# A change to a kernel

A Trainium2 kernel in raw Bass. Each change is traced through the code before it is run; then its result is given, and at the end why.

## The inputs

The reference program's inputs, by name, type and shape:

~~~text
x: float32 [8, 100, 256]
ctx_2048: float32 [8, 1444, 256]
mask_BxSxS2_ff0: float32 [8, 100, 1444]
mask_BxS2_bk0: bool [8, 1444]
L0_xattn_decay: float32 []
L0_xattn_W_in: float32 [256, 256]
L0_xattn_b_in: float32 [256]
L0_xattn_W_out: float32 [256, 256]
L0_xattn_b_out: float32 [256]
L0_xattn_gamma: float32 [256]
L0_xattn_beta: float32 [256]
L0_ffn_gate_weight: float32 [16, 256]
L0_ffn_gate_up_weights: float32 [16, 352, 256]
L0_ffn_down_weights: float32 [16, 256, 176]
L0_ffn_shared_gate_up: float32 [704, 256]
L0_ffn_shared_down: float32 [256, 352]
L1_ffn_gate_weight: float32 [8, 256]
L1_ffn_gate_lora_A: float32 [16, 256]
L1_ffn_gate_lora_B: float32 [8, 16]
L1_ffn_gate_up_proj: float32 [8, 256, 256]
L1_ffn_down_proj: float32 [8, 128, 256]
L1_ffn_gup_lora_A: float32 [8, 16, 256]
L1_ffn_gup_lora_B: float32 [8, 256, 16]
L1_ffn_down_lora_A: float32 [8, 16, 128]
L1_ffn_down_lora_B: float32 [8, 256, 16]
L2_xattn_Wq: float32 [256, 256]
L2_xattn_bq: float32 [256]
L2_xattn_Wk: float32 [256, 256]
L2_xattn_bk: float32 [256]
L2_xattn_Wv: float32 [256, 256]
L2_xattn_bv: float32 [256]
L2_ffn_gate_weight: float32 [32, 256]
L2_ffn_gate_up_proj: float32 [32, 192, 256]
L2_ffn_down_proj: float32 [32, 256, 96]
L2_ffn_similarity: float32 [32, 32]
L3_ffn_Wr: float32 [32, 256]
L3_ffn_U: float32 [32, 256, 16]
L3_ffn_V: float32 [32, 16, 256]
L3_ffn_attr: float32 [32, 32]
L3_ffn_Wa: float32 [1, 32]
~~~

## The kernel

This version passes the check below. Parts that the changes do not touch are left out, as marked.

~~~python
from contextlib import ExitStack
import numpy as np
import concourse.bass as bass
from concourse import mybir
F32 = mybir.dt.float32
F32R = mybir.dt.float32r
BF16 = mybir.dt.bfloat16
U32 = mybir.dt.uint32
U8 = mybir.dt.uint8
ACT = mybir.ActivationFunctionType
ALU = mybir.AluOpType
AX = mybir.AxisListType
B, Q, D, T = 8, 100, 256, 1444
TOK = B * Q
DM = D // 128
HT = TOK // 2
PAST = T - Q
HEADS, HD = 16, 16
SETS, GRP, PAD = 4, 4, 32
VW = HD + 1
LN_EPS = 1e-5
FAR = -1.0e30
FULL = PAST // 128
# ... lines 24 to 29 stand in the diff
class Ffn:
    chunks_before = 0
    def __init__(self, name, norm, experts, top, chunks, shared=0, gated=True):
        self.name, self.E, self.K, self.C, self.shared, self.gated = name, experts, top, chunks, shared, gated
        self.rep = 128 // experts
# ... lines 35 to 38 left out
        self.cols = DM * (2 if gated else 1) * 128
        self.head = 3 - chunks % 2
    def loop(self, eng, step):
        for c in range(self.head):
            step(c, c % 2)
        pairs = (self.C - 1 - self.head) // 2
# ... lines 45 to 48 left out
        step(self.C - 1, (self.C - 1) % 2)
FFN0 = Ffn("l0", "n2", 16, 4, 25, shared=3)
FFN1 = Ffn("l1", "n4", 8, 2, 8)
FFN2 = Ffn("l2", "n6", 32, 8, 24)
FFN3 = Ffn("l3", "n8", 32, 2, 4, gated=False)
# ... lines 54 to 70 left out
class Chain:
    def __init__(self, eng, sem):
        self.eng, self.sem, self.n, self.base = eng, sem, 0, 0
    def add(self, ins):
        ins.then_inc(self.sem, 1)
        self.n += 1
    def wait(self):
        self.eng.wait_ge(self.sem, self.base + self.n)
    def link(self, ins):
        self.add(ins)
        self.wait()
    def enter(self, i, first, per):
        self.base = (i - first) * per
# ... lines 84 to 88 left out
def build(nc, d, out):
    ctx = ExitStack()
    with ctx:
        def sb(name, shape, dt=F32):
            return ctx.enter_context(nc.sbuf_tensor("sb_" + name, shape, dt))
        sems = {}
        def sem(name):
            if name not in sems:
                sems[name] = ctx.enter_context(nc.semaphore(name))
            return sems[name]
# ... lines 99 to 104 stand in the diff
        yT = sb("yT", [128, DM, TOK])
        ident = sb("ident", [128, 128])
        flip = sb("flip", [128, 128])
        identb = sb("identb", [Q, Q], BF16)
# ... lines 109 to 115 left out
        WC = FFN0.cols + D
        wraw = [sb(f"wraw{i}", [128, WC]) for i in range(2)]
        sg = [sb(f"sg{i}", [128, HT]) for i in range(2)]
        hb = [sb(f"hb{i}", [128, HT]) for i in range(2)]
        gate = {0: sb("gate0", [128, DM, 16]), 1: sb("gate1", [128, DM, 8]),
                2: sb("gate2", [128, DM, 32]), 3: sb("gate3", [128, DM, 32])}
        awcol = sb("awcol", [128, 1])
        awmat = sb("awmat", [128, 128])
        simb = sb("simb", [128, 128])
        with ExitStack() as halves:
            def half(name, n):
                return halves.enter_context(nc.sbuf_tensor("sb_" + name, [128, n], F32R))
            whi = [half(f"whi{i}", WC) for i in range(2)]
            wlo = [half(f"wlo{i}", WC) for i in range(2)]
# ... lines 130 to 133 left out
        parts = nc.dram_tensor("parts", (3, B, D, T), BF16).ap()
        merged_w = nc.dram_tensor("merged_w", (FFN1.C, 128, WC), F32).ap()
        def ar(at, n, p=128):
            return arena[0:p, at:at + n]
# ... lines 138 to 174 stand in the diff
        rsum = ar(28530, B, Q)
        v8 = ar(28540, B * 8, Q).rearrange("p (b k) -> p b k", b=B)
        i8 = ar(28610, B * 8, Q).bitcast(U32).rearrange("p (b k) -> p b k", b=B)
# ... lines 178 to 184 left out
        first = ar(6440, B * 16, Q).rearrange("p (b j i) -> p b j i", b=B, j=4)
# ... lines 186 to 195 left out
        pr = [tl(1200 * i, 1200).rearrange("p (c q) -> p c q", c=NCH) for i in range(2)]
        qs = [tl(2400 + 800 * i, 800).bitcast(BF16).rearrange("p (h q) -> p h q", h=HEADS) for i in range(2)]
        xs = [tl(4000 + 768 * i, 768, Q).bitcast(BF16).rearrange("p (h t r) -> p h t r", h=HEADS, t=6) for i in range(2)]
        xr = tl(5536, D, Q).rearrange("p (h r) -> p h r", h=HEADS)
        nm = [tl(5792 + 8 * i, 8, Q).bitcast(BF16) for i in range(2)]
        ot = tl(5808, SETS * Q)
# ... lines 202 to 206 left out
        bias = [ar(11920 + T * i, T, Q) for i in range(2)]
        sc = ar(14808, T, Q)
        pb = [ar(16252, T, Q), ar(27000, T, Q)]
# ... lines 210 to 222 left out
        def v_load(eng, b):
            eng.dma_start(vnat[:, 0:FULL, :], d["ctx"][bass.ds(b, 1), 0:FULL * 128, :]
                          .rearrange("a (c p) d -> p (a c) d", p=128)).then_inc(sem("in_vnat"), 16)
            eng.dma_start(vnat[0:CA, FULL:NCH, :], d["ctx"][bass.ds(b, 1), FULL * 128:T, :]
# ... lines 227 to 236 left out
        def _(sp):
            def load(name, dst, src, **kw):
                sp.dma_start(dst, src, **kw).then_inc(sem(name), 16)
            load("in_x", x[:, :, :], d["x"].rearrange("b q d -> q b d"))
            load("in_const", ident[:, :], d["ident"])
# ... lines 242 to 247 stand in the diff
            load("in_l0w", bout_b, d["b_out"].partition_broadcast(Q))
            load("in_l0w", gam_b, d["gamma"].partition_broadcast(Q))
# ... lines 250 to 266 stand in the diff
            for e in range(8):
                s = slice(16 * e, 16 * e + 16)
                load("in_blk", bblk[s, :, :].rearrange("p c (g n) -> p c g n", g=2)[:, :, :, s],
                     d["gupB"][e].rearrange("r c g f -> r c g f"))
# ... lines 271 to 286 stand in the diff
                        sp.wait_ge(sem("ffn_wl"), 2 * f.base + 2 * c - 2)
                    sp.dma_start(wraw[k][:, 0:f.cols + D], w[bass.ds(c, 1), :, :].rearrange("a p n -> p (a n)"))\
                        .then_inc(sem(f"{f.name}_w{k}"), 16)
                f.loop(sp, step)
            ffn_loads(FFN0, d["l0_w"])
            sp.wait_ge(sem("l1_vfree"), 1)
            v_load(sp, 1)
            with sp.Fori(0, (B - 2) // 2) as i:
                for k in range(2):
                    b = i * 2 + (k + 2)
                    sp.wait_ge(sem("l1_vfree"), b)
                    sp.sem_inc(sem("sp_turns"), 1)
                    v_load(sp, b)
                    for s in range(SETS):
                        sp.wait_ge(sem("l1_sc"), b * (3 * HEADS) + 3 * GRP * (s + 1))
                        sp.sem_inc(sem("sp_turns"), 1)
                        stack_loads(sp, b, k, s)
            sp.wait_ge(sem("merged_out"), 32)
            ffn_loads(FFN1, merged_w)
            def key_loads(name, b, k, masked):
                sp.wait_ge(sem(name + "_sc"), b + 1)
                sp.sem_inc(sem("sp_turns"), 1)
                sp.dma_start(ctT[k][:, :, :], d["ctxT"][bass.ds(b, 1), :, :].rearrange("a (m p) k -> p (a m) k", p=128))\
                    .then_inc(sem(f"{name}_ink{k}"), 16)
                sp.wait_ge(sem(name + "_scfree"), b + 1)
                sp.sem_inc(sem("sp_turns"), 1)
                if masked:
                    sp.dma_start(bias[k], d["mask"][bass.ds(b, 1), :, :].rearrange("a q k -> q (a k)"))\
                        .then_inc(sem(f"{name}_inm{k}"), 16)
                else:
                    sp.dma_start(mk8[k], d["bkmask"][bass.ds(b, 1), :].rearrange("a k -> (a k)").partition_broadcast(Q))\
                        .then_inc(sem(f"{name}_inm{k}"), 16)
            def value_loads(name, b, k):
                sp.wait_ge(sem(name + "_o"), b + 1)
                sp.sem_inc(sem("sp_turns"), 1)
                sp.dma_start(vn2[k][:, 0:FULL, :], d["ctx"][bass.ds(b, 1), 0:FULL * 128, :]
                             .rearrange("a (c p) d -> p (a c) d", p=128)).then_inc(sem(f"{name}_inv{k}"), 16)
                at = FULL * 128
                for j, n in enumerate(CB):
                    sp.dma_start(vn2[k][0:n, FULL + j, :], d["ctx"][bass.ds(b, 1), at:at + n, :]
                                 .rearrange("a p d -> p (a d)")).then_inc(sem(f"{name}_inv{k}"), 16)
                    at += n
            def single_loads(name, masked):
                key_loads(name, 0, 0, masked)
                with sp.Fori(0, B // 2 - 1) as i:
# ... lines 332 to 338 left out
            sp.wait_ge(sem("w_ready"), w_count("l1r"))
            load("in_qkv", wqkv[:, :, :, :], d["wqkvT"].rearrange("w (m p) e -> p w m e", p=128))
            load("in_qkv", bqk[:, :, :], d["bqk"])
            load("in_qkv", bv_b, d["bv"].partition_broadcast(Q))
            single_loads("l2a", True)
            ffn_loads(FFN2, d["l2_w"])
            sp.wait_ge(sem("w_ready"), w_count("l2r"))
            single_loads("l3a", False)
            ffn_loads(FFN3, d["l3_w"])
            for j in range(4):
                sp.wait_ge(sem("l3_x"), j + 1)
                sp.dma_start(out[2 * j:2 * j + 2, :, :].rearrange("b q d -> q b d"), x[:, 2 * j:2 * j + 2, :])\
                    .then_inc(sem("out_done"), 16)
            sp.wait_ge(sem("out_done"), 64)
        @block.gpsimd
        def _(pool):
            ch = Chain(pool, sem("pool_own"))
            def wait_register(name, value):
                pool.wait_ge(sem(name), value)
                pool.sem_inc(sem("pool_turns"), 1)
            pool.memset(mhalf[:, :], -0.5).then_inc(sem("mhalf_set"), 1)
# ... lines 360 to 366 stand in the diff
            ch.link(pool.memset(farb[:, :], 0.0))
            pool.affine_select(out=farb[:, :], in_=farb[:, :], pattern=[[-1, Q]], compare_op=ALU.is_ge, fill=FAR,
                               base=0, channel_multiplier=1).then_inc(sem("far_ready"), 1)
            def norm(name):
                pool.wait_ge(sem("stat"), NORMS.index(name) + 1)
                ch.link(pool.tensor_scalar(rstd[:, :], mv[:, :, 1], LN_EPS, None, ALU.add))
# ... lines 373 to 375 left out
            def low_halves(f, n):
                for m in range(DM):
                    pool.wait_ge(sem("xhi"), DM * n + m + 1)
                    pool.tensor_tensor(xlo[:, m, :], xnT[:, m, :], xhi[:, m, :], ALU.subtract).then_inc(sem("xlo"), 1)
                def step(c, k):
                    for part, (a, z) in enumerate(((0, f.cols), (f.cols, f.cols + D))):
                        wait_register("ffn_wh", 2 * f.base + 2 * c + (part + 1))
                        pool.tensor_tensor(wlo[k][:, a:z], wraw[k][:, a:z], whi[k][:, a:z], ALU.subtract)\
                            .then_inc(sem("ffn_wl"), 1)
                f.loop(pool, step)
            def prepare_queries(b, k, step):
# ... lines 387 to 391 left out
                elif step == 1:
                    ins = pool.tensor_tensor(xr, src, xs[k][:, :, 0, :], ALU.subtract)
                elif step == 2:
                    ins = pool.tensor_copy(xs[k][:, :, 3:5, :], xr.unsqueeze(2).broadcast_to([Q, HEADS, 2, HD]))
                else:
                    ins = pool.tensor_tensor(xs[k][:, :, 5, :], xr, xs[k][:, :, 3, :], ALU.subtract)
                ins.then_inc(sem("l1_xs"), 1)
                wait_register("l1_xs", b * 4 + (step + 1))
            def copy_values(b, k, c):
# ... lines 401 to 407 left out
                if c == NCH - 1:
                    pool.wait_ge(sem("l1_vaug"), b * NCH + NCH)
                    pool.sem_inc(sem("l1_vfree"), 1)
            def masks(b, nk, k=None):
                for h in range(HEADS):
                    wait_register("l1_exp", (b * HEADS + h) * 4 + 8)
                    tail = pr[h % 2][0:CA, FULL:NCH, :]
                    pool.affine_select(out=tail, in_=tail, pattern=[[-CA, 2], [1, Q]], compare_op=ALU.is_ge, fill=0.0,
                                       base=PAST - FULL * 128, channel_multiplier=-1).then_inc(sem("l1_masked"), 1)
                    if nk is not None and h < NCH:
# ... lines 418 to 429 stand in the diff
                pool.wait_ge(sem("value_ones"), k + 1)
            norm("n3")
            pool.wait_ge(sem("xn"), xn_count("n3"))
# ... lines 433 to 445 left out
            low_halves(FFN1, 1)
# ... lines 447 to 451 left out
            with pool.Fori(0, B // 2) as i:
                b = i * 2
                stage_queries("l2a", yT, b, 0)
                stage_queries("l2a", yT, b + 1, 1)
# ... lines 456 to 458 left out
            pool.wait_ge(sem("xnT"), xnT_count("n7"))
            with pool.Fori(0, B // 2) as i:
                b = i * 2
                stage_queries("l3a", xnT, b, 0)
                stage_queries("l3a", xnT, b + 1, 1)
            norm("n8")
            low_halves(FFN3, 3)
        @block.scalar
        def _(act):
            ch = Chain(act, sem("act_own"))
# ... lines 469 to 485 stand in the diff
                        act.wait_ge(sem("tr"), tr_count(name, 4 * (j + 1)))
                        act.activation(dst[:, m, j * HT:(j + 1) * HT], ps[:, 2 * j + m, 0:HT], ACT.Copy)\
                            .then_inc(sem("xnT"), 1)
            def router(r, f):
                act.wait_ge(sem("r_shift"), ROUTERS.index(r) + 1)
                act.activation(rp[:, 0:B * f.E], rp[:, 0:B * f.E], ACT.Exp).then_inc(sem("r_exp"), 1)
                for j in range(2):
                    act.wait_ge(sem("r_wT"), ROUTERS.index(r) * B + 4 * (j + 1))
                    act.activation(Wb[:, j * HT:(j + 1) * HT], ps[:, 5 + j, 0:HT], ACT.Copy)\
                        .then_inc(sem("w_ready"), 1)
            def weights_high(f, c, k, part):
                a, z = ((0, f.cols), (f.cols, f.cols + D))[part]
                if part == 0:
                    act.wait_ge(sem(f"{f.name}_w{k}"), 16 * (c // 2 + 1) if isinstance(c, int) else c[1])
                c = c[0] if isinstance(c, tuple) else c
                if not isinstance(c, int) or c >= 2:
                    act.wait_ge(sem(f.name + ("_gu_done", "_down_done")[part]), 2 * c - 2)
                act.activation(whi[k][:, a:z], wraw[k][:, a:z], ACT.Copy).then_inc(sem("ffn_wh"), 1)
            def tokens_high(f):
                for m in range(DM):
                    act.wait_ge(sem("xnT"), xnT_count(f.norm))
                    act.activation(xhi[:, m, :], xnT[:, m, :], ACT.Copy).then_inc(sem("xhi"), 1)
                for part in range(2):
                    weights_high(f, 0, 0, part)
            def ffn(f):
                nm = f.name
                def high(c, hf):
# ... lines 513 to 515 left out
                    act.activation(hhi[hf][:, :], hb[hf][:, :], ACT.Copy).then_inc(sem("ffn_hh"), 1)
# ... lines 517 to 529 left out
                pairs = (f.C - 1 - f.head) // 2
# ... lines 531 to 534 left out
                        step(c + 1, 1 - f.head % 2, i * 16 + 16 * ((f.head + 2) // 2 + 1))
                step(f.C - 1, (f.C - 1) % 2, None)
                high(f.C - 1, 1)
                for m in range(DM):
# ... lines 539 to 544 stand in the diff
            act.wait_ge(sem("w_ready"), w_count("l0"))
            for n in range(3):
                act.wait_ge(sem(f"parts_out{n}"), 16 * ((DM * B + 2 - n) // 3))
            v_load(act, 0)
# ... lines 549 to 553 left out
            def query_copy(b, k, n):
                act.wait_ge(sem("l1_qtr"), b * 2 + (n + 1))
                act.activation(qs[k][0:96, 8 * n:8 * n + 8, :],
                               ps[0:96, 7, :].bitcast(BF16)[:, 0:8 * Q].rearrange("p (h q) -> p h q", h=8), ACT.Copy)\
                    .then_inc(sem("bank7"), 1)
            def max_copy(b, k, s):
                act.wait_ge(sem("l1_mtr"), b * SETS + (s + 1))
                act.activation(qs[k][96:97, GRP * s:GRP * s + GRP, :],
                               ps[96:97, 7, 0:GRP * Q].rearrange("p (h q) -> p h q", h=GRP), ACT.Copy).then_inc(sem("bank7"), 1)
            def sums_copies(b):
                act.wait_ge(sem("l1_pv"), b * HEADS + (HEADS + 2))
                for g in range(GRP):
                    act.activation(ot[32 * g:32 * g + VW, :], ps[32 * g:32 * g + VW, 6, 0:SETS * Q], ACT.Copy).then_inc(sem("l1_ot"), 1)
            def exps(b, h):
                n = b * HEADS + h
                act.wait_ge(sem("l1_pv"), n + 1)
                for j in range(3):
                    act.wait_ge(sem("l1_sc"), n * 3 + (j + 1 + 6 * HEADS))
                    for c0, c1, rows in (((0, 4, 128),), ((4, 8, 128),), ((8, 10, 128), (10, 12, CA)))[j]:
                        act.activation(pr[h % 2][0:rows, c0:c1, :],
                                       ps[0:rows, 3 + j, (c0 - 4 * j) * Q:(c1 - 4 * j) * Q].rearrange("p (c q) -> p c q", q=Q),
                                       ACT.Exp, scale=HD ** -0.5).then_inc(sem("l1_exp"), 1)
# ... lines 576 to 600 left out
            router("l1r", FFN1)
            ffn(FFN1)
            transposed("n5")
            def single(name):
                act.sem_inc(sem(name + "_pt"), 3)
                def body(b, k):
                    act.wait_ge(sem(name + "_max"), b + 1)
                    act.activation(pb[k], sc, ACT.Exp, bias=nmx, accum_out=ssum).then_inc(sem(name + "_exp"), 1)
                    for j in range(3):
                        act.wait_ge(sem(name + "_ptr"), b * 3 + (j + 1))
                        if j < 2:
                            act.activation(ptt[:, 4 * j:4 * j + 4, :],
                                           ps[:, 3 + j, 0:4 * Q].rearrange("p (c q) -> p c q", c=4), ACT.Copy)\
                                .then_inc(sem(name + "_pt"), 1)
                        else:
                            ch.add(act.activation(ptt[:, 8:10, :],
                                                  ps[:, 5, 0:2 * Q].rearrange("p (c q) -> p c q", c=2), ACT.Copy))
                            ch.add(act.activation(ptt[0:CB[0], 10, :], ps[0:CB[0], 5, 2 * Q:3 * Q], ACT.Copy))
                            act.activation(ptt[0:CB[1], 11, :], ps[0:CB[1], 5, 3 * Q:4 * Q], ACT.Copy)\
                                .then_inc(sem(name + "_pt"), 1)
                with act.Fori(0, B // 2) as i:
                    b = i * 2
                    ch.enter(i, 0, 4)
                    body(b, 0)
                    body(b + 1, 1)
                    ch.leave(B // 2, 4)
# ... lines 627 to 634 left out
            tokens_high(FFN3)
            router("l3r", FFN3)
            ffn(FFN3)
        @block.tensor
# ... lines 639 to 647 stand in the diff
                    pe.wait_ge(sem("merged"), 2 * (c - 1))
                k = 2 + 2 * (c % 2)
                for m in range(DM):
                    last = mm(ps[:, k, m * 256:m * 256 + 256], agup[:, m * 128:m * 128 + 128], bblk[:, c, :], True, True)
                last = mm(ps[:, k + 1, 0:D], adn[:, c, :], bdn, True, True)
                last.then_inc(sem("lora"), 1)
            for m in range(DM):
                last = mm(ps[:, 6, m * 8:m * 8 + 8], glA[:, m * 128:m * 128 + 128], glB, True, True)
            last.then_inc(sem("lora_gate"), 1)
            pe.wait_ge(sem("wkv_ready"), 1)
            pe.wait_ge(sem("in_l0w"), 96)
            for e in range(DM):
                for m in range(DM):
                    last = mm(ps[:, 7, e * B:(e + 1) * B], winT[:, m, e * 128:e * 128 + 128], wkv[:, m, :], m == 0, m == DM - 1)
            last.then_inc(sem("s1_done"), 1)
            pe.wait_ge(sem("s1_ready"), 2)
            for b in range(B):
                for m in range(DM):
                    last = mm(ps[0:Q, b // 2, (b % 2) * D:(b % 2) * D + D], s1r[:, m, b, :], woutT[:, m, :], m == 0, m == DM - 1)
            last.then_inc(sem("summed"), 1)
            def transposes(name):
                for b in range(B):
                    pe.wait_ge(sem("xn"), xn_count(name, b + 1))
                    for m in range(DM):
                        last = pe.transpose(ps[:, 2 * (b // 4) + m, (b % 4) * Q:(b % 4) * Q + Q],
                                            xn[:, b, m * 128:m * 128 + 128], ident[0:Q, 0:Q])
                    last.then_inc(sem("tr"), 1)
            def router(name, r, f, n):
                pe.wait_ge(sem("xnT"), xnT_count(name))
                for b in range(B):
                    for m in range(DM):
                        last = mm(ps[0:Q, 4, b * f.E:(b + 1) * f.E], xnT[:, m, b * Q:(b + 1) * Q], gate[n][:, m, :], m == 0, m == DM - 1)
                last.then_inc(sem("r_logits"), 1)
                if r == "l2r":
                    pe.wait_ge(sem("l2r_onehot"), 1)
                    for b in range(B):
                        last = pe.transpose(ps[:, 5 + b // 4, (b % 4) * Q:(b % 4) * Q + Q],
                                            oh[:, b * 256 + 128:b * 256 + 256], ident[0:Q, 0:Q])
# ... lines 686 to 694 left out
            def ffn(f):
# ... lines 696 to 712 left out
                def down(c, k, hf, first):
# ... lines 714 to 716 left out
                    for m in range(DM):
                        at = f.cols + m * 128
                        last = products(ps[:, 4 + 2 * m + hf, 0:HT], whi[k], wlo[k], at, at + 128, hhi[hf][:, :], hlo[hf][:, :],
                                        first, True, skip_group_check=True)
# ... lines 721 to 760 left out
            def skip_turns(turn, n):
                pe.wait_ge(sem("bank7"), turn)
                pe.sem_inc(sem("bank7"), n)
            def a_head(b, k, h):
# ... lines 765 to 770 left out
                for j, a in enumerate(A0):
                    pe.wait_ge(sem("l1_amax"), b * (3 * HEADS) + (3 * h + j + 1))
# ... lines 773 to 831 left out
            pe.sem_inc(sem("l1_pv"), 2)
            pe.sem_inc(sem("l1_sc"), 6 * HEADS)
# ... lines 834 to 855 left out
            pe.wait_ge(sem("xnT"), xnT_count("n5"))
# ... lines 857 to 872 left out
            def single(name, new):
# ... lines 874 to 906 left out
                pe.sem_inc(sem(name + "_sc"), 2)
                pe.sem_inc(sem(name + "_o"), 2)
# ... lines 909 to 925 left out
            pe.wait_ge(sem("xnT"), xnT_count("n7"))
            single("l3a", False)
            transposes("n8")
            router("n8", "l3r", FFN3, 3)
            pe.wait_ge(sem("w_ready"), w_count("l3r"))
            for hf in range(2):
                last = mm(ps[:, 1 + 2 * hf, 0:HT], awmat[:, :], Wb[:, hf * HT:(hf + 1) * HT], True, True)
            last.then_inc(sem("l3_gate"), 1)
            ffn(FFN3)
        @block.vector
        def _(dve):
            ch = Chain(dve, sem("dve_own"))
# ... lines 938 to 978 stand in the diff
                ch.wait()
                for b in range(B):
                    last = dve.bn_aggr(mv[:, b, :], stat[:, b, :])
# ... lines 982 to 984 left out
                dve.wait_ge(sem("rstd"), NORMS.index(name) + 1)
            def norm(name, src=x):
                stats(name, src)
# ... lines 988 to 1001 stand in the diff
                add(dve.tensor_tensor(xn[:, 2 * j:2 * j + 2, :], xn[:, 2 * j:2 * j + 2, :], ps[0:Q, j, :].rearrange("q (b d) -> q b d", b=2), ALU.add))
            ch.wait()
            link(dve.tensor_tensor(xn[:, :, :], xn[:, :, :], bc(bout_b.unsqueeze(1), [Q, B, D]), ALU.add))
            norm("n1", xn)
            dve.wait_ge(sem("xn"), xn_count("n1"))
            link(dve.tensor_tensor(xn[:, :, :], xn[:, :, :], bc(gam_b.unsqueeze(1), [Q, B, D]), ALU.mult))
            link(dve.tensor_tensor(x[:, :, :], x[:, :, :], xn[:, :, :], ALU.add))
            link(dve.tensor_tensor(x[:, :, :], x[:, :, :], bc(bet_b.unsqueeze(1), [Q, B, D]), ALU.add))
            def router(r, f):
# ... lines 1011 to 1015 left out
                link(dve.tensor_reduce(rmx, v3(rl), AX.X, ALU.max))
                dve.tensor_tensor(v3(rp), v3(rl), bc(rmx.unsqueeze(2), [Q, B, E]), ALU.subtract).then_inc(sem("r_shift"), 1)
                dve.wait_ge(sem("r_exp"), ROUTERS.index(r) + 1)
                link(dve.tensor_reduce(rsum, v3(rp), AX.X, ALU.add))
                link(dve.reciprocal(rsum, rsum))
                link(dve.tensor_tensor(v3(rp), v3(rp), bc(rsum.unsqueeze(2), [Q, B, E]), ALU.mult))
# ... lines 1022 to 1024 left out
                ch.wait()
                for b in range(B):
                    add(dve.max_index(i8[:, b, :], v8[:, b, :], src[:, b, :]))
                ch.wait()
# ... lines 1029 to 1033 left out
                if r != "l2r":
                    link(ins)
                    link(dve.tensor_reduce(v3(rsel), o.rearrange("q b k e -> q b e k"), AX.X, ALU.add))
                    link(dve.tensor_tensor(w, v3(rp), v3(rsel), ALU.mult))
# ... lines 1038 to 1043 left out
                else:
# ... lines 1045 to 1052 left out
                    ch.wait()
# ... lines 1054 to 1057 left out
                    ch.wait()
# ... lines 1059 to 1062 left out
                    ch.wait()
# ... lines 1064 to 1081 left out
                if r == "l3r":
# ... lines 1083 to 1086 left out
                    ch.wait()
            def ffn(f):
                nm = f.name
                def unit(c, hf, weighted):
                    if f.gated:
                        dve.wait_ge(sem("ffn_silu"), 2 * f.base + 2 * c + (hf + 1))
                        if weighted:
                            link(dve.tensor_tensor(sg[hf][:, :], sg[hf][:, :], Wb[:, hf * HT:(hf + 1) * HT], ALU.mult))
# ... lines 1095 to 1100 left out
                    dve.tensor_tensor(hb[hf][:, :], a, o, ALU.mult).then_inc(sem(nm + "_h"), 1)
                def low(c, hf):
                    dve.wait_ge(sem("ffn_hh"), 2 * f.base + 2 * c + (hf + 1))
                    dve.tensor_tensor(hlo[hf][:, :], hb[hf][:, :], hhi[hf][:, :], ALU.subtract).then_inc(sem("ffn_hl"), 1)
# ... lines 1105 to 1110 left out
                head = f.C if f.C <= 4 else 3
                for c in range(head):
                    step(c, c >= f.shared)
                if head < f.C:
                    with dve.Fori(head, f.C, 1) as c:
                        ch.enter(c, head, 2)
                        step(c, True)
                        ch.leave(f.C - head, 2)
                low(f.C - 1, 1)
                dve.wait_ge(sem(nm + "_down_done"), 2 * f.C)
                for m in range(DM):
                    dve.tensor_copy(yT[:, m, HT:TOK], ps[:, 5 + 2 * m, 0:HT]).then_inc(sem("ffn_yT"), 1)
                for j in range(4):
                    dve.wait_ge(sem("ffn_back"), 4 * f.index + j + 1)
                    o = ps[0:Q, j, :].rearrange("q (b d) -> q b d", b=2)
                    ins = dve.tensor_tensor(x[:, 2 * j:2 * j + 2, :], x[:, 2 * j:2 * j + 2, :], o, ALU.add)
                    if nm == "l3":
                        ins.then_inc(sem("l3_x"), 1)
                    else:
# ... lines 1130 to 1135 stand in the diff
            ffn(FFN0)
            norm("n3")
            def l1_o(b):
# ... lines 1139 to 1141 left out
                link(dve.tensor_tensor(att[:, :, :], o[:, :, 0:HD], bc(den[:, :].unsqueeze(2), [Q, HEADS, HD]), ALU.mult))
                dve.sem_inc(sem("bank7"), 1)
                xb = x[:, bass.ds(b, 1), :].rearrange("q a d -> q (a d)")
                add(dve.tensor_tensor(xb, xb, att[:, :, :].rearrange("q h v -> q (h v)"), ALU.add))
            def l1_a(b, k):
                for h in range(HEADS):
# ... lines 1148 to 1150 left out
                    for j in range(3):
                        dve.wait_ge(sem("l1_a"), b * (3 * HEADS) + (3 * h + j + 1))
                        dve.tensor_reduce(mx[:, h % GRP, j:j + 1], ps[0:Q, j, 0:AW], AX.X, ALU.max).then_inc(sem("l1_amax"), 1)
                    if h % GRP == GRP - 1:
                        dve.wait_ge(sem("l1_amax"), b * (3 * HEADS) + (3 * h + 6))
                        dve.tensor_reduce(nm[k][:, GRP * s:GRP * s + GRP], mx[:, :, :], AX.X, ALU.max, negate=True)\
# ... lines 1157 to 1160 left out
            with dve.Fori(1, B // 2) as i:
                ch.enter(i, 1, 6)
# ... lines 1163 to 1166 left out
                ch.leave(B // 2 - 1, 6)
            l1_o(B - 1)
            ch.wait()
            norm("n4")
            router("l1r", FFN1)
            ffn(FFN1)
# ... lines 1173 to 1181 left out
            def single(name, masked):
                def front(b, k, n):
# ... lines 1184 to 1190 left out
                    dve.scalar_tensor_tensor(sc, flat, D ** -0.5, bias[k], ALU.mult, ALU.add).then_inc(sem(name + "_scfree"), 1)
                    dve.wait_ge(sem(name + "_scfree"), b + 3)
                    dve.tensor_reduce(nmx, sc, AX.X, ALU.max, negate=True).then_inc(sem(name + "_max"), 1)
                def middle(b, k):
# ... lines 1195 to 1198 left out
                    dve.tensor_scalar(pb[k], pb[k], rsm, None, ALU.mult).then_inc(sem(name + "_p"), 1)
                def end(b):
# ... lines 1201 to 1203 left out
                dve.sem_inc(sem(name + "_scfree"), 2)
                dve.sem_inc(sem(name + "_ofree"), 1)
# ... lines 1206 to 1296 left out
~~~

## The check

Each version is built for the chip and then run in the instruction-level simulator with its race detector on. The run must end, and the outputs must be finite and agree with the reference within bounds. A version can fail by a data race, a semaphore race, a deadlock, NaN or inf, wrong values, a read of memory that it has not written, or a refusal by the build. The simulator fills memory that was never written with NaN and refuses most reads of bytes that still belong to an earlier tile.

## Change 1, to the kernel above

~~~diff
--- before.py
+++ after.py
@@ -24,6 +24,9 @@
 NCH = 12
 CA = (T - FULL * 128) // 2
 CB = (PAST - FULL * 128, Q)
+UNITS = DM * B
+RING = 11
+EARLY = 10
 LAG = 3
 AW = T // 3 + 1
 A0 = (0, T // 3, T - AW)
@@ -99,6 +102,8 @@
         x = sb("x", [Q, B, D])
         xn = sb("xn", [Q, B, D])
         xnT = sb("xnT", [128, DM, TOK])
+        with nc.sbuf_tensor("sb_l0w", [128, 2 * DM * D], F32) as l0w:
+            pass
         xhi = sb("xhi", [128, DM, TOK], F32R)
         with nc.sbuf_tensor("sb_xlo", [128, DM, TOK], F32R) as xlo:
             pass
@@ -138,37 +143,34 @@
         def tl(at, n, p=128):
             return tail[0:p, at:at + n]
         ps = ctx.enter_context(nc.psum_tensor("ps", [128, 8, 512], F32))
-        ct = [ar(1444 * i, T) for i in range(3)]
-        part = [ar(4332 + 2166 * i, 2166).bitcast(BF16).rearrange("p (t k) -> p t k", t=3) for i in range(3)]
-        rest = [ar(10830 + 1444 * i, T) for i in range(2)]
-        crow = ar(13718, T)
-        krow = ar(15162, T)
-        orow = ar(16606, T)
-        prod = ar(18050, T)
-        dk = ar(19850, 2)
-        csum = ar(19840, 2)
-        wkv = ar(19850, DM * B).rearrange("p (m b) -> p m b", m=DM)
-        s1 = ar(19870, DM * B).rearrange("p (m b) -> p m b", m=DM)
-        s1r = ar(19900, DM * B * Q).rearrange("p (m b q) -> p m b q", m=DM, b=B)
-        winT = ar(21600, DM * D).rearrange("p (m e) -> p m e", m=DM)
-        woutT = ar(22200, DM * D).rearrange("p (m e) -> p m e", m=DM)
-        bin_c = ar(22800, DM)
-        bout_b = ar(22810, D, Q)
-        gam_b = ar(23070, D, Q)
-        bet_b = ar(23330, D, Q)
-        ones1 = ar(23600, 128)
-        agup = ar(23800, D)
-        bblk = ar(24060, 2048).rearrange("p (c n) -> p c n", c=FFN1.C)
-        adn = ar(26110, 1024).rearrange("p (c n) -> p c n", c=FFN1.C)
-        bdn = ar(27140, D)
-        glA = ar(27400, D, 16)
-        glB = ar(27660, 8, 16)
-        sim1 = ar(27700, 32, 32)
-        attr_r = ar(27740, 32)
-        wa_b = ar(27780, 32)
-        aw_t = ar(27820, 32)
+        ct = [ar(T * i, T) for i in range(RING)]
+        part = [ar(22100 + 2166 * i, 2166).bitcast(BF16).rearrange("p (t k) -> p t k", t=3) for i in range(3)]
+        rest = [ar(28600 + T * i, T) for i in range(2)]
+        crow = tl(4096, T)
+        orow, krow = ct[RING - 2:]
+        prod = xnT[:, :, :].rearrange("p m t -> p (m t)")[:, 0:T]
+        csum = ar(31500, 2)
+        dk = ar(31510, 2)
+        wkv = ar(31520, DM * B).rearrange("p (m b) -> p m b", m=DM)
+        s1 = ar(31540, DM * B).rearrange("p (m b) -> p m b", m=DM)
+        bin_c = ar(31560, DM)
+        bout_b = ar(31600, D, Q)
+        gam_b = ar(31860, D, Q)
+        bet_b = ar(32120, D, Q)
+        s1r = yT[:, :, :].rearrange("p m (b q) -> p m b q", b=B)
+        winT = l0w[:, 0:DM * D].rearrange("p (m e) -> p m e", m=DM)
+        woutT = l0w[:, DM * D:2 * DM * D].rearrange("p (m e) -> p m e", m=DM)
+        agup = ar(15900, D)
+        bblk = ar(16160, 2048).rearrange("p (c n) -> p c n", c=FFN1.C)
+        adn = ar(18210, 1024).rearrange("p (c n) -> p c n", c=FFN1.C)
+        bdn = ar(19240, D)
+        glA = ar(19500, D, 16)
+        glB = ar(19760, 8, 16)
+        attr_r = ar(19840, 32)
+        wa_b = ar(19880, 32)
+        aw_t = ar(19920, 32)
         mgu = tl(0, FFN1.C * FFN1.cols).rearrange("p (c n) -> p c n", c=FFN1.C)
-        mdn = ar(30400, FFN1.C * D).rearrange("p (c n) -> p c n", c=FFN1.C)
+        mdn = ar(20000, FFN1.C * D).rearrange("p (c n) -> p c n", c=FFN1.C)
         rl = ar(28000, B * 32, Q)
         rp = ar(28260, B * 32, Q)
         rmx = ar(28520, B, Q)
@@ -242,6 +244,10 @@
             load("in_const", flip[:, :], d["flip"])
             load("in_const", iota[:, :], d["iota"].partition_broadcast(Q))
             load("in_decay", dk[:, 0:1], d["decay"].partition_broadcast(128))
+            def ct_load(u):
+                sp.dma_start(ct[u % RING], d["ctxT"][u // DM, (u % DM) * 128:(u % DM) * 128 + 128, :]).then_inc(sem(f"in_ct{u % 2}"), 16)
+            for u in range(RING - 2):
+                ct_load(u)
             load("in_l0w", winT, d["winT"].rearrange("(m p) e -> p m e", p=128))
             load("in_l0w", woutT, d["woutT"].rearrange("(m p) e -> p m e", p=128))
             load("in_l0w", bin_c, d["b_in"])
@@ -250,17 +256,12 @@
             load("in_l0w", bet_b, d["beta"].partition_broadcast(Q))
             for n in range(4):
                 load("in_gate", gate[n][:, :, :], d[f"gate{n}T"].rearrange("(m p) e -> p m e", p=128))
-            def ct_load(u):
-                sp.dma_start(ct[u % 3], d["ctxT"][u // DM, (u % DM) * 128:(u % DM) * 128 + 128, :]).then_inc(sem(f"in_ct{u % 3}"), 16)
-            for u in range(3):
-                ct_load(u)
             load("in_lora", mgu[:, :, :], d["l1_gu"].rearrange("c p n -> p c n"))
             load("in_lora", mdn[:, :, :], d["l1_dn"].rearrange("c p n -> p c n"))
             load("in_lora", agup, d["gupA"])
             load("in_lora", bdn, d["dnB"])
             load("in_lora", glA, d["glA"])
             load("in_lora", glB, d["glB"])
-            load("in_lora", sim1, d["sim"])
             load("in_lora", attr_r, d["attr"])
             load("in_lora", wa_b, d["Wa"].partition_broadcast(128))
             sp.wait_ge(sem("zeroed"), 4)
@@ -271,16 +272,21 @@
                 load("in_blk", adn[s, :, s], d["dnA"][e])
             for j in range(4):
                 load("in_blk", simb[32 * j:32 * j + 32, 32 * j:32 * j + 32], d["sim"])
-            for u in range(DM * B):
+            for u in range(RING - 2, RING):
+                if u == RING - 2:
+                    sp.wait_ge(sem("crow_ready"), 1)
+                ct_load(u)
+            for u in range(UNITS):
+                if u + RING < UNITS:
+                    sp.wait_ge(sem("rest_done"), u + 1)
+                    ct_load(u + RING)
+                if u == 8:
+                    sp.wait_ge(sem("merged"), 2 * FFN1.C)
+                    sp.dma_start(merged_w[:, :, 0:FFN1.cols].rearrange("c p n -> p c n"), mgu).then_inc(sem("merged_out"), 16)
+                    sp.dma_start(merged_w[:, :, FFN1.cols:WC].rearrange("c p n -> p c n"), mdn).then_inc(sem("merged_out"), 16)
                 sp.wait_ge(sem("kl_done"), u + 1)
                 sp.dma_start(parts[:, u // DM, (u % DM) * 128:(u % DM) * 128 + 128, :].rearrange("t p k -> p t k"), part[u % 3])\
                     .then_inc(sem(f"parts_out{u % 3}"), 16)
-                if u + 3 < DM * B:
-                    sp.wait_ge(sem("rest_done"), u + 1)
-                    ct_load(u + 3)
-            sp.wait_ge(sem("merged"), 2 * FFN1.C)
-            sp.dma_start(merged_w[:, :, 0:FFN1.cols].rearrange("c p n -> p c n"), mgu).then_inc(sem("merged_out"), 16)
-            sp.dma_start(merged_w[:, :, FFN1.cols:WC].rearrange("c p n -> p c n"), mdn).then_inc(sem("merged_out"), 16)
             def ffn_loads(f, w):
                 def step(c, k):
                     if not isinstance(c, int) or c >= 2:
@@ -360,7 +366,6 @@
             pool.memset(bblk[:, :, :], 0.0).then_inc(sem("zeroed"), 1)
             pool.memset(adn[:, :, :], 0.0).then_inc(sem("zeroed"), 1)
             pool.memset(simb[:, :], 0.0).then_inc(sem("zeroed"), 1)
-            pool.memset(ones1, 1.0).then_inc(sem("zeroed"), 1)
             pool.memset(ot, 0.0).then_inc(sem("zeroed"), 1)
             pool.wait_ge(sem("in_const"), 48)
             ch.link(pool.tensor_copy(identb[:, :], ident[0:Q, 0:Q]))
@@ -418,12 +423,16 @@
                         copy_values(b + 1, nk, h)
                     if k is not None and h >= NCH:
                         prepare_queries(b + 2, k, h - NCH)
-            for u in range(DM * B):
+            def lowest(u):
                 pool.wait_ge(sem("km_done"), u + 1)
                 pool.tensor_tensor(part[u % 3][:, 2, :], rest[u % 2], part[u % 3][:, 1, :], ALU.subtract).then_inc(sem("kl_done"), 1)
             norm("n0")
+            for u in range(EARLY):
+                lowest(u)
             norm("n1")
             norm("n2")
+            for u in range(EARLY, UNITS):
+                lowest(u)
             low_halves(FFN0, 0)
             for k in range(2):
                 pool.memset(vaug[k][:, :, :, HD], 1.0).then_inc(sem("value_ones"), 1)
@@ -469,17 +478,17 @@
             act.wait_ge(sem("in_decay"), 16)
             act.activation(dk[:, 1:2], dk[:, 0:1], ACT.Sigmoid).then_inc(sem("decayed"), 1)
             act.sem_inc(sem("l1_exp"), 4)
-            for u in range(DM * B + 1):
-                if u < DM * B:
-                    act.wait_ge(sem(f"in_ct{u % 3}"), 16 * (u // 3 + 1))
-                    if u >= 3:
-                        act.wait_ge(sem(f"parts_out{u % 3}"), 16 * (u // 3))
-                    act.activation(part[u % 3][:, 0, :], ct[u % 3], ACT.Copy).then_inc(sem("kh_done"), 1)
-                if u:
-                    act.wait_ge(sem("rest_done"), u)
-                    act.activation(part[(u - 1) % 3][:, 1, :], rest[(u - 1) % 2], ACT.Copy).then_inc(sem("km_done"), 1)
-            act.wait_ge(sem("aw_dot"), 1)
-            act.activation(awcol[:, :], aw_t[:, 0:1], ACT.Sigmoid).then_inc(sem("aw_sig"), 1)
+            def high_parts(first, end):
+                for u in range(first, end + 1):
+                    if u < end:
+                        act.wait_ge(sem(f"in_ct{u % 2}"), 16 * (u // 2 + 1))
+                        if u >= 3:
+                            act.wait_ge(sem(f"parts_out{u % 3}"), 16 * (u // 3))
+                        act.activation(part[u % 3][:, 0, :], ct[u % RING], ACT.Copy).then_inc(sem("kh_done"), 1)
+                    if u > first:
+                        act.wait_ge(sem("rest_done"), u)
+                        act.activation(part[(u - 1) % 3][:, 1, :], rest[(u - 1) % 2], ACT.Copy).then_inc(sem("km_done"), 1)
+            high_parts(0, EARLY)
             def transposed(name, dst=xnT):
                 for j in range(2):
                     for m in range(DM):
@@ -539,6 +548,9 @@
                     act.wait_ge(sem(f.name + "_down_done"), 2 * f.C)
                     act.activation(yT[:, m, 0:HT], ps[:, 4 + 2 * m, 0:HT], ACT.Copy).then_inc(sem("ffn_yT"), 1)
             transposed("n2")
+            high_parts(EARLY, UNITS)
+            act.wait_ge(sem("aw_dot"), 1)
+            act.activation(awcol[:, :], aw_t[:, 0:1], ACT.Sigmoid).then_inc(sem("aw_sig"), 1)
             act.wait_ge(sem("merged_out"), 32)
             tokens_high(FFN0)
             router("l0", FFN0)
@@ -639,9 +651,9 @@
         def _(pe):
             def mm(o, l, r, start, stop, **kw):
                 return pe.matmul(o, l, r, start=start, stop=stop, **kw)
-            pe.wait_ge(sem("zeroed"), 5)
+            pe.wait_ge(sem("zeroed"), 4)
             pe.wait_ge(sem("in_const"), 48)
-            pe.wait_ge(sem("in_lora"), 9 * 16)
+            pe.wait_ge(sem("in_lora"), 8 * 16)
             pe.wait_ge(sem("in_blk"), 20 * 16)
             for c in range(FFN1.C):
                 if c >= 2:
@@ -938,41 +950,6 @@
             link, add = ch.link, ch.add
             def bc(ap, shape):
                 return ap.broadcast_to(shape)
-            dve.sem_inc(sem("l1_amax"), 3)
-            dve.wait_ge(sem("decayed"), 1)
-            link(dve.memset(orow, 1.0))
-            link(dve.tensor_scalar(krow, orow, dk[:, 1:2], None, ALU.mult))
-            link(dve.tensor_tensor_scan(crow[:, ::-1], krow, orow, 0.0, ALU.mult, ALU.add))
-            link(dve.tensor_reduce(csum[:, 0:1], crow, AX.X, ALU.add))
-            for u in range(DM * B):
-                dve.wait_ge(sem(f"in_ct{u % 3}"), 16 * (u // 3 + 1))
-                add(dve.tensor_tensor_reduce(out=prod, in0=ct[u % 3], in1=crow, scale=1.0 / T, scalar=0.0, op0=ALU.mult, op1=ALU.add,
-                                             accum_out=wkv[:, u % DM, u // DM:u // DM + 1]))
-                dve.wait_ge(sem("kh_done"), u + 1)
-                if u >= 2:
-                    dve.wait_ge(sem("kl_done"), u - 1)
-                ch.wait()
-                dve.tensor_tensor(rest[u % 2], ct[u % 3], part[u % 3][:, 0, :], ALU.subtract).then_inc(sem("rest_done"), 1)
-            dve.engine_nop().then_inc(sem("wkv_ready"), 1)
-            dve.wait_ge(sem("in_lora"), 9 * 16)
-            link(dve.tensor_tensor(aw_t, attr_r, wa_b, ALU.mult))
-            dve.tensor_reduce(aw_t[:, 0:1], aw_t, AX.X, ALU.add).then_inc(sem("aw_dot"), 1)
-            for c in range(FFN1.C):
-                dve.wait_ge(sem("lora"), c + 1)
-                k = 2 + 2 * (c % 2)
-                dve.scalar_tensor_tensor(mgu[:, c, :], ps[:, k, :], 2.0, mgu[:, c, :], ALU.mult, ALU.add).then_inc(sem("merged"), 1)
-                dve.scalar_tensor_tensor(mdn[:, c, :], ps[:, k + 1, 0:D], 2.0, mdn[:, c, :], ALU.mult, ALU.add).then_inc(sem("merged"), 1)
-            dve.wait_ge(sem("lora_gate"), 1)
-            dve.wait_ge(sem("in_gate"), 64)
-            add(dve.scalar_tensor_tensor(gate[1][:, :, :], ps[:, 6, 0:16].rearrange("p (m e) -> p m e", m=DM), 2.0, gate[1][:, :, :], ALU.mult, ALU.add))
-            dve.wait_ge(sem("in_blk"), 20 * 16)
-            add(dve.tensor_scalar(awmat[:, :], ident[:, :], -1.0, 1.0, ALU.mult, ALU.add))
-            ch.wait()
-            link(dve.tensor_tensor(simb[:, :], simb[:, :], awmat[:, :], ALU.mult))
-            link(dve.tensor_tensor(simb[:, :], simb[:, :], ident[:, :], ALU.add))
-            dve.wait_ge(sem("aw_sig"), 1)
-            link(dve.memset(awmat[:, :], 0.2 / FFN3.rep))
-            link(dve.tensor_scalar(awmat[:, :], awmat[:, :], awcol[:, :], None, ALU.mult))
             def stats(name, src):
                 for b in range(B):
                     add(dve.bn_stats(stat[:, b, :], src[:, b, :]))
@@ -988,14 +965,46 @@
                 for b in range(B):
                     dve.tensor_scalar(xn[:, b, :], src[:, b, :], mv[:, b, 0:1], rstd[:, b:b + 1], ALU.subtract, ALU.mult)\
                         .then_inc(sem("xn"), 1)
+            dve.sem_inc(sem("l1_amax"), 3)
+            dve.wait_ge(sem("decayed"), 1)
+            link(dve.memset(orow, 1.0))
+            link(dve.tensor_scalar(krow, orow, dk[:, 1:2], None, ALU.mult))
+            dve.tensor_tensor_scan(crow[:, ::-1], krow, orow, 0.0, ALU.mult, ALU.add).then_inc(sem("crow_ready"), 1)
+            dve.wait_ge(sem("crow_ready"), 1)
+            link(dve.tensor_reduce(csum[:, 0:1], crow, AX.X, ALU.add))
+            def split(u):
+                dve.wait_ge(sem("kh_done"), u + 1)
+                if u >= 2:
+                    dve.wait_ge(sem("kl_done"), u - 1)
+                dve.tensor_tensor(rest[u % 2], ct[u % RING], part[u % 3][:, 0, :], ALU.subtract).then_inc(sem("rest_done"), 1)
             dve.wait_ge(sem("in_x"), 16)
             norm("n0")
+            for u in range(UNITS):
+                dve.wait_ge(sem(f"in_ct{u % 2}"), 16 * (u // 2 + 1))
+                link(dve.tensor_tensor_reduce(out=prod, in0=ct[u % RING], in1=crow, scale=1.0 / T, scalar=0.0, op0=ALU.mult, op1=ALU.add,
+                                              accum_out=wkv[:, u % DM, u // DM:u // DM + 1]))
+                if u % 2:
+                    split(u // 2)
+            dve.engine_nop().then_inc(sem("wkv_ready"), 1)
+            dve.wait_ge(sem("in_lora"), 8 * 16)
+            link(dve.tensor_tensor(aw_t, attr_r, wa_b, ALU.mult))
+            dve.tensor_reduce(aw_t[:, 0:1], aw_t, AX.X, ALU.add).then_inc(sem("aw_dot"), 1)
+            for c in range(FFN1.C):
+                dve.wait_ge(sem("lora"), c + 1)
+                k = 2 + 2 * (c % 2)
+                dve.scalar_tensor_tensor(mgu[:, c, :], ps[:, k, :], 2.0, mgu[:, c, :], ALU.mult, ALU.add).then_inc(sem("merged"), 1)
+                dve.scalar_tensor_tensor(mdn[:, c, :], ps[:, k + 1, 0:D], 2.0, mdn[:, c, :], ALU.mult, ALU.add).then_inc(sem("merged"), 1)
+            dve.wait_ge(sem("lora_gate"), 1)
+            dve.wait_ge(sem("in_gate"), 64)
+            add(dve.scalar_tensor_tensor(gate[1][:, :, :], ps[:, 6, 0:16].rearrange("p (m e) -> p m e", m=DM), 2.0, gate[1][:, :, :], ALU.mult, ALU.add))
             dve.wait_ge(sem("s1_done"), 1)
             for m in range(DM):
                 link(dve.tensor_scalar(csum[:, 1:2], csum[:, 0:1], bin_c[:, m:m + 1], 1.0 / T, ALU.mult, ALU.mult))
                 link(dve.tensor_scalar(s1[:, m, :], ps[:, 7, m * B:(m + 1) * B], csum[:, 1:2], None, ALU.add))
             for m in range(DM):
                 dve.tensor_copy(s1r[:, m, :, :], bc(s1[:, m, :].unsqueeze(2), [128, B, Q])).then_inc(sem("s1_ready"), 1)
+            for u in range(UNITS // 2, EARLY):
+                split(u)
             dve.wait_ge(sem("summed"), 1)
             dve.wait_ge(sem("xn"), xn_count("n0"))
             for j in range(4):
@@ -1130,6 +1139,16 @@
                         add(ins)
                 ch.wait()
             norm("n2")
+            for u in range(EARLY, UNITS):
+                split(u)
+            dve.wait_ge(sem("in_blk"), 20 * 16)
+            add(dve.tensor_scalar(awmat[:, :], ident[:, :], -1.0, 1.0, ALU.mult, ALU.add))
+            ch.wait()
+            link(dve.tensor_tensor(simb[:, :], simb[:, :], awmat[:, :], ALU.mult))
+            link(dve.tensor_tensor(simb[:, :], simb[:, :], ident[:, :], ALU.add))
+            dve.wait_ge(sem("aw_sig"), 1)
+            link(dve.memset(awmat[:, :], 0.2 / FFN3.rep))
+            link(dve.tensor_scalar(awmat[:, :], awmat[:, :], awcol[:, :], None, ALU.mult))
             for n in range(3):
                 dve.wait_ge(sem(f"parts_out{n}"), 16 * ((DM * B + 2 - n) // 3))
             router("l0", FFN0)
~~~

### Trace

1. Hunks in order.
- Constants: UNITS = 16, RING = 11, EARLY = 10.
- `l0w` (1024 words per partition) is allocated and released just before `xhi`, so it shares `xhi`'s bytes.
- Arena views: `ct` gets 11 slots, `orow, krow = ct[9], ct[10]`, `crow` moves to the tail, `prod` to `xnT`, `s1r` to `yT`. `ones1` and `sim1` go.
- sp: `ct_load(0..8)` is issued early with semaphores `in_ct{u % 2}`. Slots 9 and 10 load after `crow_ready`, and 11 to 15 inside the parts loop. The `merged_w` stores move to u == 8.
- pool: one memset fewer, and `lowest` is split at 10.
- act: `high_parts(0,10)` and `(10,16)`; the awcol sigmoid moves later.
- PE: `zeroed` 4, `in_lora` 128.
- DVE: the `crow` work comes first, then `norm("n0")`, then the 16 weighted sums with `split(u//2)`, then the merges. Splits 8 and 9 follow s1, splits 10 to 15 follow n2, and the awmat/simb work follows those.

2. Do the arena views overlap? `ct` ends at 11*1444 = 15884. `agup` is 15900-16156, `bblk` 16160-18208, `adn` 18210-19234, `bdn` 19240-19496, `glA` 19500-19756, `glB` 19760-19768. The 32-word views end at 19952, and `mdn` is 20000-22048. `part` is 22100-28598, `rest` 28600-31488, and the small views run 31500 to 32376. The old `mdn` reached 32448, so the end is in bounds. They are disjoint.

3. Tail: `mgu` occupies 0-4096, `crow` 4096-5540, `ot` starts at 5808. `xr` at 5536 touches `crow`, but it is used only in layer 1, long after the last weighted sum. Router views from 28000 overlap `part[2]` and `rest`; DVE waits for all `parts_out` before `router("l0", ...)`, and those stores follow `kl_done`. Safe.

4. Are the borrowed buffers live? `l0w` is loaded under `in_l0w` (six loads, 96) and PE waits for 96. `xhi` is first written in `tokens_high(FFN0)`, after `xnT` of n2, which descends from `summed`. `prod` in `xnT` is written by linked DVE instructions, and act overwrites it only after the n2 transposes. `s1r` in `yT` is read before `summed`; the next write of those bytes is pool's `xlo`, which waits for `xhi`. These orders hold.

5. `orow` and `krow` are each linked. The scan increments `crow_ready`; sp waits `crow_ready` >= 1 before loading slots 9 and 10. The later reduce reads only `crow`. No conflict there.

6. Counts. `zeroed`: bblk, adn, simb, ot = 4. `in_lora`: mgu, mdn, agup, bdn, glA, glB, attr, wa = 8, so 128. `in_blk`: 8 + 8 + 4 = 20, so 320. All match.

7. Can the engines block one another? sp u=0 needs `rest_done` 1, from split(0) at DVE trip 1, which needs only loads 0 and 1. Load 12 needs `rest_done` 2 and follows the wait for `kl_done` 1; act produces `km_done` 1 after `rest_done` 1, and pool is past n0. Load 15 needs `rest_done` 5, made at DVE trip 9, before trip 15 needs the load. At sp u=8, `merged` 16 comes from DVE after trip 15; PE's lora work needs only earlier loads. Act at u=9 needs `parts_out0` >= 48, parts 0, 3 and 6, all stored before sp's u=8 wait. Splits 8 and 9 need `kl_done` 7 and 8, reachable.

8. Second half: act finishes `transposed("n2")`, then at u=10 needs `parts_out1` 48 (parts 1, 4, 7), and at u=11 `parts_out2` 48 (parts 2, 5, 8). DVE split(10) needs `kh_done` 11 and `kl_done` 9; split(12) needs `kl_done` 11, from pool `lowest(10)` after its n2 norm. The last trip, 15, needs `kl_done` 14. `aw_sig` comes after act's second half, and DVE waits for it only after its last split. No cycle appears.

9. Slot reuse: `ct_load(u + 11)` waits `rest_done` u+1. Split(u) follows the linked weighted sum of u and `kh_done` u+1, so every reader has finished. `rest[u % 2]` is guarded by `kl_done` u-1, itself after `km_done`. PSUM: merges use banks 2 to 5, the gate 6, s1 7, `summed` 0 to 3; that part of the order is unaltered.

10. Does an `in_ct` wait identify its load? Before, `ct[u % 3]` went with `in_ct{u % 3}`: load u+3 came after `rest_done` u+1, which followed the wait for load u, so one load was in flight per semaphore. Now `for u in range(RING - 2): ct_load(u)` issues loads 0 to 8 with no wait among them. `in_ct0` receives 0, 2, 4, 6, 8, and `in_ct1` receives 1, 3, 5, 7.

11. The first consumers are act's `act.wait_ge(sem("in_ct0"), 16)`, then its copy of `ct[0]`, and the same DVE threshold before the weighted sum of `ct[0]`. With five loads outstanding the semaphore heads for 80, and its first 16 counts may mix increments of loads 0, 2 and 4. The Trainium skill's page "DMA: Bandwidth & Descriptors" says a DMA's engines finish independently, completion is not FIFO per issuing engine, and two DMAs in flight sharing one semaphore let a wait pass before the earlier has fully landed; it asks for one semaphore per in-flight slot.

12. Could another line close this? At u=2 the wait is `in_ct0` >= 32, with loads 4, 6 and 8 possibly outstanding. DVE's `norm("n0")` only delays it; its `in_x` wait covers another DMA, and act has no such delay. Loads 9 and 10 wait on `crow_ready`, not on an `in_ct` value. Load 11 waits `rest_done` 1, which implies only that the ambiguous threshold passed. All loads being on sp's queue does not keep their increments apart on a shared semaphore. On DVE only the totals, 128 per semaphore, are unambiguous (u = 14 and 15). Nothing closes DVE's earlier waits or act's first ones.

13. Weighing: views, lifetimes, counts and wait cycles hold. The shared `in_ct0`/`in_ct1` fault is structural: the first `ct` wait can be met by increments of different DMAs. It would also permit a premature read of `ct`, but the ambiguous wait is met first. The forecast is a semaphore race, the remaining doubt being whether the detector treats loads of one queue as ordered.

Verdict before the run: it fails with a semaphore race (chance of passing: 14 in 100).

### Result

The version failed with a semaphore race.

~~~text
SemaphoreRace: Activation (I-1654) waits for semaphore $103 in_ct0 >= 16, which can be met by SP (I-57) (incremented it to 16) and also by SP (I-65) (incremented it to 80): on hardware the wait may pass after either.
~~~

## Trying a fix

Steps 10 and 11 found this fault. The message's Activation wait `in_ct0` >= 16 guards `ct[0]`; SP's I-57 raises it to 16, so it is load 0, and I-65 raises it to 80, so it is load 8, the fifth on that semaphore. Each slot needs its own.

~~~diff
--- before.py
+++ after.py
@@ -246,5 +246,5 @@
             load("in_decay", dk[:, 0:1], d["decay"].partition_broadcast(128))
             def ct_load(u):
-                sp.dma_start(ct[u % RING], d["ctxT"][u // DM, (u % DM) * 128:(u % DM) * 128 + 128, :]).then_inc(sem(f"in_ct{u % 2}"), 16)
+                sp.dma_start(ct[u % RING], d["ctxT"][u // DM, (u % DM) * 128:(u % DM) * 128 + 128, :]).then_inc(sem(f"in_ct{u % RING}"), 16)
             for u in range(RING - 2):
                 ct_load(u)
@@ -482,5 +482,5 @@
                 for u in range(first, end + 1):
                     if u < end:
-                        act.wait_ge(sem(f"in_ct{u % 2}"), 16 * (u // 2 + 1))
+                        act.wait_ge(sem(f"in_ct{u % RING}"), 16 * (u // RING + 1))
                         if u >= 3:
                             act.wait_ge(sem(f"parts_out{u % 3}"), 16 * (u // 3))
@@ -981,5 +981,5 @@
             norm("n0")
             for u in range(UNITS):
-                dve.wait_ge(sem(f"in_ct{u % 2}"), 16 * (u // 2 + 1))
+                dve.wait_ge(sem(f"in_ct{u % RING}"), 16 * (u // RING + 1))
                 link(dve.tensor_tensor_reduce(out=prod, in0=ct[u % RING], in1=crow, scale=1.0 / T, scalar=0.0, op0=ALU.mult, op1=ALU.add,
                                               accum_out=wkv[:, u % DM, u // DM:u // DM + 1]))
~~~

Each slot has one load in flight. Loads 0 to 10 raise eleven semaphores to 16; loads 11 to 15 raise the first five to 32, each after `rest_done` u + 1, which follows both engines' waits for the slot's first load. Issue order and blocking stay as traced. The new risk is nine more semaphores against the 256 on the core, of which some are reserved and left-out lines may use many; a fault hidden behind this one is also possible. A pass is more likely. Chance of passing: 80 in 100.

The patched version passed the check.

The pass confirms that one semaphore per slot, with waits of 16 and then 32, removes the race, and that the nine added semaphores still fit. The patched version was not run on a chip. The patch cures the fault: all nine early loads stay in flight, no wait is added, and no part of the change is given up. The three lines depend on one another and were tested only together.

## Why change 1 failed

The deciding rule is in the message and in the Trainium skill's page "DMA: Bandwidth & Descriptors": a DMA's engines finish independently, so two DMAs in flight on one semaphore can fill a threshold before the earlier has landed.

Before the change, `ct_load(u + 3)` followed `rest_done` u+1, and so both engines' waits on load u.

A chip could be harmed too: by that page the copy or weighted sum may read a slot partly unfilled (not run).

The trace in hindsight. Steps 10 to 12 decided it, and they hold. The result settles the doubt left in step 13: the detector does not accept loads of one queue as ordered for this wait. Steps 7 and 8 lean on the norm hand-offs, whose lines are partly left out; the patched version's pass agrees with their finding of no wait cycle. The premature read of `ct` named in step 13 has the same cause, and the patched version lacks it.

To carry over. When a change deepens DMA prefetch, count how many loads can be in flight on each completion semaphore. Where a wait counts only some of the loads on its semaphore, order each load that it does not count after that wait, or after the increments that it counts. One semaphore per ring slot does this when each slot's next load comes after every wait on its previous one. A wait for the total of all the loads on a semaphore needs no such split.
